# A change to a kernel

A Trainium2 kernel in raw Bass. Each change is traced through the code before it is run; then its result is given, and at the end why.

## The inputs

From the reference program:

~~~python
kernel_name = 'mk_conv_seq_d2_conv_nchw512_r2_399a17'
~~~

The reference program's inputs, by name, type and shape:

~~~text
x: float32 [16, 256, 32, 32]
L0_conv_theta_w: float32 [32, 256]
L0_conv_phi_w: float32 [32, 256]
L0_conv_g_w: float32 [128, 256]
L0_conv_o_w: float32 [256, 128]
L0_conv_gamma: float32 []
L1_conv_inhibition_filter: float32 [27]
~~~

## The kernel

This version passes the check below.

~~~python
from contextlib import ExitStack
import concourse.bass as bass
from concourse import mybir
ALU = mybir.AluOpType
ACT = mybir.ActivationFunctionType
AXIS = mybir.AxisListType
F32 = mybir.dt.float32
F32R = mybir.dt.float32r
P = 128
def attention_then_channel_filter(nc, x, theta_wT, phi_wT, g_wT, o_w, gamma, taps, out, ring):
    B, C, HW = x.shape
    K = theta_wT.shape[1]
    CG = g_wT.shape[1]
    SIDE = 32
    M = HW // 4
    TAPS = taps.shape[1]
    CT = C // P
    MT = M // P
    HALF = HW // 2
    NT = HALF // P
    MH = M // 2
    R_SHIFT = 3 * K
    SHIFT_ROWS = 2 * 2 * NT
    K_AUG = R_SHIFT + SHIFT_ROWS
    REACH = TAPS // 2
    K_EDGE = 3 * 2 * REACH
    EDGE_LOADS = 3 * 2 * 16
    assert HW == SIDE * SIDE and C == 2 * P and CG == P and K == 32 and HALF == 512
    PAIRS = B // 2
    x_v = x.rearrange("b (t p) n -> b p t n", p=P)
    out_v = out.rearrange("b (t p) n -> b p t n", p=P)
    with ExitStack() as ctx:
        def sb(name, shape, dt=F32):
            return ctx.enter_context(nc.sbuf_tensor(name, shape, dt))
        def sem(name):
            return ctx.enter_context(nc.semaphore(name))
        tp_raw = sb("tp_raw", [P, CT, 2, K])
        g_raw = sb("g_raw", [P, CT, P])
        tp_w = sb("tp_w", [P, CT, 4, K], F32R)
        g_hi_w = sb("g_hi_w", [P, CT, CG], F32R)
        g_lo_w = sb("g_lo_w", [P, CT, CG], F32R)
        o_sb = sb("o_sb", [P, CT, CG])
        gamma_sb = sb("gamma_sb", [P, 1])
        taps_sb = sb("taps_sb", [1, TAPS])
        ring_sb = sb("ring_sb", [1, 2 * C])
        band_rev = sb("band_rev", [P, CT, C])
        band = sb("band", [P, CT, C])
        band_hi = sb("band_hi", [P, CT, C], F32R)
        band_lo = sb("band_lo", [P, CT, C], F32R)
        edge_w = sb("edge_w", [K_EDGE, CT * P], F32R)
        w2 = sb("w2", [P, C])
        w2_hi = sb("w2_hi", [P, C], F32R)
        w2_lo = sb("w2_lo", [P, C], F32R)
        ident = sb("ident", [P, P])
        ident_r = sb("ident_r", [P, P], F32R)
        own_tile = sb("own_tile", [SHIFT_ROWS, 2 * NT, P])
        x_raw = sb("x_raw", [P, 2, CT, HW])
        x_hi = sb("x_hi", [P, 2, CT, HW], F32R)
        x_lo = sb("x_lo", [P, 2, CT, HW], F32R)
        x_edge = sb("x_edge", [K_EDGE, 2, CT, HW], F32R)
        theta_aug = sb("theta_aug", [P, 2, HW], F32R)
        phi_aug = sb("phi_aug", [P, 2, M], F32R)
        thetaphi = sb("thetaphi", [2 * K, 2, HALF])
        thetaphi_rest = sb("thetaphi_rest", [2 * K, 2, HALF])
        phi_pool = sb("phi_pool", [K, M])
        g_pool = sb("g_pool", [P, M])
        g_hi = sb("g_hi", [P, M], F32R)
        g_lo = sb("g_lo", [P, M], F32R)
        value_hi = sb("value_hi", [P, 2, MT, C], F32R)
        value_lo = sb("value_lo", [P, 2, MT, C], F32R)
        neg_max = sb("neg_max", [P, 2 * NT])
        exp_sum = sb("exp_sum", [P, 2 * NT])
        shift_parts = sb("shift_parts", [P, 2 * NT, 2], F32R)
        prob = sb("prob", [P, 2, MT, HALF])
        prob_hi = sb("prob_hi", [P, 2, MT, HALF], F32R)
        prob_lo = sb("prob_lo", [P, 2, MT, HALF], F32R)
        y = sb("y", [P, 2, CT, HW])
        psX = ctx.enter_context(nc.psum_tensor("psX", [P, 2, HALF], F32))
        psZ = ctx.enter_context(nc.psum_tensor("psZ", [P, 2, HALF], F32))
        psY = ctx.enter_context(nc.psum_tensor("psY", [P, 2, HALF], F32))
        psV = ctx.enter_context(nc.psum_tensor("psV", [P, 2, HALF], F32))
        scores_ps = [psX, psZ]
        thetaphi_ps = [psY[:, 0, :], psY[:, 1, :]]
        g_ps = [psV[:, 0, :], psY[:, 0, :]]
        value_ps = psV[:, 1, :]
        out_ps = [[psV[:, 1, :], psV[:, 0, :]], [psY[:, 1, :], psV[:, 0, :]]]
        last_out_ps = [out_ps[0], [psY[:, 1, :], psY[:, 0, :]]]
        w2_ps = psV[:, 1, 0:C]
        shift_ps = psZ[0:SHIFT_ROWS, 0, 0:P]
        ln_sum_ps = psZ[:, 1, 0:2 * NT]
        shift_sum_ps = psZ[:, 1, 2 * NT:4 * NT]
        proj_w_loaded = sem("proj_w_loaded")
        g_w_loaded = sem("g_w_loaded")
        g_w_hi_ready = sem("g_w_hi_ready")
        g_w_ready = sem("g_w_ready")
        o_loaded = sem("o_loaded")
        taps_loaded = sem("taps_loaded")
        ring_zeroed = sem("ring_zeroed")
        ring_filled = sem("ring_filled")
        ring_ready = sem("ring_ready")
        ring_stored = sem("ring_stored")
        band_loaded = sem("band_loaded")
        band_ready = sem("band_ready")
        proj_w_hi_ready = sem("proj_w_hi_ready")
        proj_w_ready = sem("proj_w_ready")
        band_parts_ready = sem("band_parts_ready")
        edge_w_loaded = sem("edge_w_loaded")
        w2_done = sem("w2_done")
        w2_scaled = sem("w2_scaled")
        w2_hi_ready = sem("w2_hi_ready")
        w2_ready = sem("w2_ready")
        ident_zeroed = sem("ident_zeroed")
        ident_ready = sem("ident_ready")
        ident_r_ready = sem("ident_r_ready")
        own_tile_ready = sem("own_tile_ready")
        phi_ones_ready = sem("phi_ones_ready")
        x0_loaded = [sem("x0_loaded0"), sem("x0_loaded1")]
        x_loaded = [sem("x_loaded0"), sem("x_loaded1")]
        x_hi_ready = [sem("x_hi_ready0"), sem("x_hi_ready1")]
        x_lo_ready = [sem("x_lo_ready0"), sem("x_lo_ready1")]
        x_edge_loaded = [sem("x_edge_loaded0"), sem("x_edge_loaded1")]
        thetaphi_done = sem("thetaphi_done")
        thetaphi_rest_ready = sem("thetaphi_rest_ready")
        thetaphi_summed = sem("thetaphi_summed")
        theta_hi_ready = sem("theta_hi_ready")
        theta_lo_ready = sem("theta_lo_ready")
        phi_pooled = sem("phi_pooled")
        phi_hi_ready = sem("phi_hi_ready")
        phi_ready = sem("phi_ready")
        g_done = sem("g_done")
        g_pooled = sem("g_pooled")
        g_hi_ready = sem("g_hi_ready")
        g_lo_ready = sem("g_lo_ready")
        value_done = sem("value_done")
        value_hi_ready = sem("value_hi_ready")
        value_lo_ready = sem("value_lo_ready")
        scores_done = sem("scores_done")
        neg_max_ready = sem("neg_max_ready")
        exp_sum_ready = sem("exp_sum_ready")
        ln_sum_ready = sem("ln_sum_ready")
        shift_ready = sem("shift_ready")
        shift_hi_ready = sem("shift_hi_ready")
        shift_parts_ready = sem("shift_parts_ready")
        shift_rows_done = sem("shift_rows_done")
        shift_rows_ready = sem("shift_rows_ready")
        scoresT_done = sem("scoresT_done")
        prob_ready = sem("prob_ready")
        prob_hi_ready = sem("prob_hi_ready")
        prob_lo_ready = sem("prob_lo_ready")
        x_used = sem("x_used")
        out_done = sem("out_done")
        out_evacuated = [[sem(f"out_evacuated{h}{f}") for f in range(CT)] for h in range(2)]
        y_stored = [sem("y_stored0"), sem("y_stored1")]
        block = ctx.enter_context(nc.Block())
        def upto(per_image, i, par, within):
            return i * (2 * per_image) + (par * per_image + within)
        def following(i, par):
            return (i, 1) if par == 0 else (i + 1, 0)
        def over_images(engine, image):
            image(0, 0)
            image(0, 1)
            with engine.Fori(1, PAIRS - 1) as i:
                image(i, 0)
                image(i, 1)
            image(PAIRS - 1, 0)
            image(PAIRS - 1, 1)
        def is_number(i):
            return isinstance(i, int)
        def has_next(i, par):
            return not (is_number(i) and i == PAIRS - 1 and par == 1)
        def has_next_but_one(i, par):
            return not (is_number(i) and i == PAIRS - 1)
        def is_last(i, par):
            return not has_next(i, par)
        def is_first(i, par):
            return is_number(i) and i == 0 and par == 0
        @block.sync
        def _(sp):
            def load(i, par):
                sp.dma_start(x_raw[:, par], x_v[2 * i + par]).then_inc(x_loaded[par], 16)
            sp.dma_start(x_raw[:, 0, :, 0:HALF], x_v[0][:, :, 0:HALF]).then_inc(x0_loaded[0], 16)
            sp.dma_start(tp_raw[:, :, 0, :], theta_wT.rearrange("(t p) k -> p t k", p=P)).then_inc(proj_w_loaded, 16)
            sp.dma_start(tp_raw[:, :, 1, :], phi_wT.rearrange("(t p) k -> p t k", p=P)).then_inc(proj_w_loaded, 16)
            sp.dma_start(x_raw[:, 0, :, HALF:HW], x_v[0][:, :, HALF:HW]).then_inc(x0_loaded[1], 16)
            sp.dma_start(g_raw[:], g_wT.rearrange("(t p) k -> p t k", p=P)).then_inc(g_w_loaded, 16)
            sp.wait_ge(ring_ready, 1)
            sp.dma_start(ring, ring_sb[0:1, :]).then_inc(ring_stored, 16)
            sp.wait_ge(ring_stored, 16)
            for t in range(CT):
                diagonals = bass.AP(tensor=ring.tensor, offset=t * P, ap=[[1, P], [1, C]])
                sp.dma_start(band_rev[:, t, :], diagonals).then_inc(band_loaded, 16)
            load(0, 1)
            def stack_edges(dst, loaded, parts):
                for n, part in enumerate(parts):
                    for e, rows in enumerate((slice(0, REACH), slice(P - REACH, P))):
                        row = (2 * n + e) * REACH
                        sp.dma_start(dst[row:row + REACH].bitcast(F32), part[rows].bitcast(F32)).then_inc(loaded, 16)
            def x_edges(i, par):
                for h in range(2):
                    sp.wait_ge(x_lo_ready[h], upto(1, i, par, 1))
                stack_edges(x_edge[:, par], x_edge_loaded[par], (x_hi[:, par], x_lo[:, par], x_hi[:, par]))
            x_edges(0, 0)
            sp.wait_ge(band_parts_ready, 2)
            hi, lo = (b[:, :, :].rearrange("p t c -> p (t c)")[:, P:P + CT * P] for b in (band_hi, band_lo))
            stack_edges(edge_w[:, :], edge_w_loaded, (hi, hi, lo))
            def image(i, par):
                if has_next(i, par):
                    x_edges(*following(i, par))
                if has_next_but_one(i, par):
                    for h in range(2):
                        sp.wait_ge(x_lo_ready[h], upto(1, i, par, 1))
                    load(i + 1, par)
                if has_next(i, par):
                    sp.wait_ge(out_evacuated[1][1], upto(1, i, par, 1))
                    sp.dma_start(out_v[2 * i + par], y[:, par]).then_inc(y_stored[par], 16)
                else:
                    for h in range(2):
                        for f in range(CT):
                            cols = slice(h * HALF, (h + 1) * HALF)
                            sp.wait_ge(out_evacuated[h][f], upto(1, i, par, 1))
                            sp.dma_start(out_v[2 * i + par][:, f, cols], y[:, par, f, cols]).then_inc(y_stored[par], 16)
            over_images(sp, image)
            sp.wait_ge(y_stored[0], 16 * PAIRS)
            sp.wait_ge(y_stored[1], 16 * (PAIRS - 1 + 4))
        @block.gpsimd
        def _(pool):
            pool.dma_start(o_sb[:], o_w.rearrange("(t p) k -> p t k", p=P)).then_inc(o_loaded, 16)
            pool.dma_start(gamma_sb[:], gamma.partition_broadcast(P)).then_inc(o_loaded, 16)
            nc.gpsimd.memset(ident[:], 0.0).then_inc(ident_zeroed, 1)
            pool.wait_ge(ident_zeroed, 1)
            nc.gpsimd.affine_select(out=ident[:], in_=ident[:], compare_op=ALU.not_equal, fill=1.0, base=0,
                                    pattern=[[-1, P]], channel_multiplier=1).then_inc(ident_ready, 1)
            nc.gpsimd.memset(own_tile[:], 1.0).then_inc(own_tile_ready, 1)
            pool.wait_ge(own_tile_ready, 1)
            nc.gpsimd.affine_select(out=own_tile[:], in_=own_tile[:], compare_op=ALU.is_ge, fill=0.0, base=0,
                                    pattern=[[-2, 2 * NT], [0, P]], channel_multiplier=1).then_inc(own_tile_ready, 1)
            pool.wait_ge(own_tile_ready, 2)
            nc.gpsimd.affine_select(out=own_tile[:], in_=own_tile[:], compare_op=ALU.is_ge, fill=0.0, base=1,
                                    pattern=[[2, 2 * NT], [0, P]], channel_multiplier=-1).then_inc(own_tile_ready, 1)
            pool.wait_ge(band_loaded, CT * 16)
            nc.gpsimd.tensor_copy(band[:], band_rev[:, :, ::-1]).then_inc(band_ready, 1)
            pool.wait_ge(band_ready, 1)
            nc.gpsimd.tensor_copy(band_hi[:], band[:]).then_inc(band_parts_ready, 1)
            pool.wait_ge(band_parts_ready, 1)
            nc.gpsimd.tensor_tensor(band_lo[:], band[:], band_hi[:].bitcast(F32), ALU.subtract).then_inc(band_parts_ready, 1)
            def x_low_of_half_0(i, par):
                cols = slice(0, HALF)
                pool.wait_ge(x_hi_ready[0], upto(1, i, par, 1))
                nc.gpsimd.tensor_tensor(x_lo[:, par, :, cols], x_raw[:, par, :, cols],
                                        x_hi[:, par, :, cols].bitcast(F32), ALU.subtract).then_inc(x_lo_ready[0], 1)
            def prob_low(i, par, h):
                pool.wait_ge(prob_hi_ready, upto(2, i, par, h + 1))
                nc.gpsimd.tensor_tensor(prob_lo[:, h], prob[:, h], prob_hi[:, h].bitcast(F32),
                                        ALU.subtract).then_inc(prob_lo_ready, 1)
            x_low_of_half_0(0, 1)
            pool.wait_ge(w2_scaled, 1)
            pool.wait_ge(w2_hi_ready, 1)
            nc.gpsimd.tensor_tensor(w2_lo[:], w2[:], w2_hi[:].bitcast(F32), ALU.subtract).then_inc(w2_ready, 1)
            def image(i, par):
                if has_next(i, par):
                    for h in range(2):
                        prob_low(i, par, h)
                if has_next_but_one(i, par):
                    x_low_of_half_0(i + 1, par)
            over_images(pool, image)
        @block.scalar
        def _(act):
            nc.scalar.preload_act_table_set("natural_log_exp_and_others")
            act.dma_start(taps_sb[:], taps).then_inc(taps_loaded, 16)
            def x_high(i, par, h):
                cols = slice(h * HALF, (h + 1) * HALF)
                act.wait_ge(x_loaded[par], 16 * (i + par))
                if not is_number(i) or i > 0:
                    act.wait_ge(x_used, upto(2, i, par, h - 3))
                nc.scalar.copy(x_hi[:, par, :, cols], x_raw[:, par, :, cols]).then_inc(x_hi_ready[h], 1)
            def take_thetaphi_rest(i, par, h):
                act.wait_ge(thetaphi_done, upto(2, i, par, h + 1))
                nc.scalar.copy(thetaphi_rest[:, h, :], thetaphi_ps[h][2 * K:4 * K, :]).then_inc(thetaphi_rest_ready, 1)
            def theta_high(i, par, h):
                act.wait_ge(thetaphi_summed, upto(2, i, par, h + 1))
                for rows in (slice(0, K), slice(K, 2 * K)):
                    nc.scalar.copy(theta_aug[rows, par, h * HALF:(h + 1) * HALF],
                                   thetaphi[0:K, h, :]).then_inc(theta_hi_ready, 1)
            def exp_sums(i, par, h):
                act.wait_ge(neg_max_ready, upto(2, i, par, h + 1))
                tiles = scores_ps[h][:, :, :].rearrange("p a (b m) -> p (a b) m", m=M)
                for t in range(NT):
                    col = h * NT + t
                    last = nc.scalar.activation(tiles[:, t, :], tiles[:, t, :], ACT.Exp,
                                                bias=neg_max[:, col:col + 1], accum_out=exp_sum[:, col:col + 1])
                last.then_inc(exp_sum_ready, 1)
            def ln_sums(i, par):
                act.wait_ge(exp_sum_ready, upto(2, i, par, 2))
                nc.scalar.activation(ln_sum_ps, exp_sum[:], ACT.Ln).then_inc(ln_sum_ready, 1)
            def probabilities(i, par, h):
                act.wait_ge(scoresT_done, upto(2, i, par, h + 1))
                nc.scalar.activation(prob[:, h], scores_ps[h][:, :, :], ACT.Exp).then_inc(prob_ready, 1)
            def probabilities_high(i, par, h):
                nc.scalar.activation(prob_hi[:, h], scores_ps[h][:, :, :], ACT.Exp).then_inc(prob_hi_ready, 1)
            def value_high(i, par):
                act.wait_ge(value_done, upto(1, i, par, 1))
                nc.scalar.copy(value_hi[:, par], value_ps.rearrange("p (t c) -> p t c", t=MT)).then_inc(value_hi_ready, 1)
            def out_of_psum(i, par, h, f):
                act.wait_ge(out_done, upto(4, i, par, 2 * h + f + 1))
                if (h, f) == (0, 0) and not (is_number(i) and i == 0):
                    act.wait_ge(y_stored[par], 16 * i)
                bank = (last_out_ps if is_last(i, par) else out_ps)[h][f]
                nc.scalar.copy(y[:, par, f, h * HALF:(h + 1) * HALF], bank).then_inc(out_evacuated[h][f], 1)
            act.wait_ge(x0_loaded[1], 16)
            nc.scalar.copy(x_hi[:, 0, :, HALF:HW], x_raw[:, 0, :, HALF:HW]).then_inc(x_hi_ready[1], 1)
            for h in range(2):
                take_thetaphi_rest(0, 0, h)
            for h in range(2):
                theta_high(0, 0, h)
            for h in range(2):
                x_high(0, 1, h)
            act.wait_ge(w2_done, 1)
            act.wait_ge(o_loaded, 2 * 16)
            nc.scalar.activation(w2[:], w2_ps, ACT.Identity, scale=gamma_sb[:, 0:1]).then_inc(w2_scaled, 1)
            nc.scalar.activation(w2_hi[:], w2_ps, ACT.Identity, scale=gamma_sb[:, 0:1]).then_inc(w2_hi_ready, 1)
            for h in range(2):
                exp_sums(0, 0, h)
            ln_sums(0, 0)
            for h in range(2):
                take_thetaphi_rest(0, 1, h)
            value_high(0, 0)
            theta_high(0, 1, 0)
            def image(i, par):
                ni, npar = following(i, par)
                ahead = has_next(i, par)
                probabilities(i, par, 0)
                if ahead and not is_first(i, par):
                    take_thetaphi_rest(ni, npar, 0)
                probabilities_high(i, par, 0)
                if ahead and not is_first(i, par):
                    take_thetaphi_rest(ni, npar, 1)
                    theta_high(ni, npar, 0)
                if ahead:
                    theta_high(ni, npar, 1)
                probabilities(i, par, 1)
                probabilities_high(i, par, 1)
                if ahead:
                    exp_sums(ni, npar, 0)
                out_of_psum(i, par, 0, 0)
                if ahead:
                    exp_sums(ni, npar, 1)
                    ln_sums(ni, npar)
                out_of_psum(i, par, 1, 0)
                if ahead:
                    value_high(ni, npar)
                if has_next_but_one(i, par):
                    x_high(i + 1, par, 1)
                out_of_psum(i, par, 1, 1)
            over_images(act, image)
        @block.vector
        def _(dve):
            nc.vector.memset(ring_sb[:], 0.0).then_inc(ring_zeroed, 1)
            nc.vector.memset(phi_aug[R_SHIFT:P, :, :].bitcast(F32), 1.0).then_inc(phi_ones_ready, 1)
            dve.wait_ge(taps_loaded, 16)
            dve.wait_ge(ring_zeroed, 1)
            mid = C - 1 - REACH
            nc.vector.tensor_copy(ring_sb[0:1, 0:REACH], taps_sb[0:1, TAPS - REACH:]).then_inc(ring_filled, 1)
            nc.vector.tensor_copy(ring_sb[0:1, mid + C:2 * C - 1], taps_sb[0:1, 0:REACH]).then_inc(ring_filled, 1)
            nc.vector.tensor_copy(ring_sb[0:1, mid:mid + TAPS], taps_sb[0:1, :]).then_inc(ring_filled, 1)
            dve.wait_ge(ring_filled, 3)
            nc.vector.tensor_scalar_add(ring_sb[0:1, C - 1:C], ring_sb[0:1, C - 1:C], 1.0).then_inc(ring_ready, 1)
            dve.wait_ge(proj_w_loaded, 2 * 16)
            nc.vector.tensor_copy(tp_w[:, :, 0:2], tp_raw[:]).then_inc(proj_w_hi_ready, 1)
            dve.wait_ge(proj_w_hi_ready, 1)
            nc.vector.tensor_tensor(tp_w[:, :, 2:4], tp_raw[:], tp_w[:, :, 0:2].bitcast(F32),
                                    ALU.subtract).then_inc(proj_w_ready, 1)
            def x_high(i, par, h):
                cols = slice(h * HALF, (h + 1) * HALF)
                dve.wait_ge(x_loaded[par], 16 * (i + par))
                if not is_number(i) or i > 0:
                    dve.wait_ge(x_used, upto(2, i, par, h - 3))
                nc.vector.tensor_copy(x_hi[:, par, :, cols], x_raw[:, par, :, cols]).then_inc(x_hi_ready[h], 1)
            def x_low_of_half_1(i, par):
                cols = slice(HALF, HW)
                dve.wait_ge(x_hi_ready[1], upto(1, i, par, 1))
                nc.vector.tensor_tensor(x_lo[:, par, :, cols], x_raw[:, par, :, cols], x_hi[:, par, :, cols].bitcast(F32),
                                        ALU.subtract).then_inc(x_lo_ready[1], 1)
            def pool2(dst, src):
                return nc.vector.tensor_reduce(dst.rearrange("p (r c) -> p r c", c=SIDE // 2),
                                               src.rearrange("p (r a c b) -> p r c a b", a=2, b=2, c=SIDE // 2),
                                               AXIS.XY, ALU.max)
            def sum_thetaphi(i, par, h):
                dve.wait_ge(thetaphi_rest_ready, upto(2, i, par, h + 1))
                nc.vector.tensor_tensor(thetaphi[:, h, :], thetaphi_ps[h][0:2 * K, :], thetaphi_rest[:, h, :],
                                        ALU.add).then_inc(thetaphi_summed, 1)
            def theta_low(i, par, h):
                cols = slice(h * HALF, (h + 1) * HALF)
                dve.wait_ge(theta_hi_ready, upto(4, i, par, 2 * h + 2))
                nc.vector.tensor_tensor(theta_aug[2 * K:3 * K, par, cols], thetaphi[0:K, h, :],
                                        theta_aug[0:K, par, cols].bitcast(F32), ALU.subtract).then_inc(theta_lo_ready, 1)
            def pool_phi(i, par, h):
                dve.wait_ge(thetaphi_summed, upto(2, i, par, h + 1))
                pool2(phi_pool[:, h * MH:(h + 1) * MH], thetaphi[K:2 * K, h, :]).then_inc(phi_pooled, 1)
            def split_phi(i, par):
                dve.wait_ge(phi_pooled, upto(2, i, par, 2))
                for rows in (slice(0, K), slice(2 * K, 3 * K)):
                    nc.vector.tensor_copy(phi_aug[rows, par, :], phi_pool[:]).then_inc(phi_hi_ready, 1)
                dve.wait_ge(phi_hi_ready, upto(2, i, par, 2))
                nc.vector.tensor_tensor(phi_aug[K:2 * K, par, :], phi_pool[:], phi_aug[0:K, par, :].bitcast(F32),
                                        ALU.subtract).then_inc(phi_ready, 1)
            def pool_g(i, par, h):
                dve.wait_ge(g_done, upto(2, i, par, h + 1))
                pool2(g_pool[:, h * MH:(h + 1) * MH], g_ps[h]).then_inc(g_pooled, 1)
            def split_g(i, par):
                dve.wait_ge(g_pooled, upto(2, i, par, 2))
                nc.vector.tensor_copy(g_hi[:], g_pool[:]).then_inc(g_hi_ready, 1)
                dve.wait_ge(g_hi_ready, upto(1, i, par, 1))
                nc.vector.tensor_tensor(g_lo[:], g_pool[:], g_hi[:].bitcast(F32), ALU.subtract).then_inc(g_lo_ready, 1)
            def value_low(i, par):
                dve.wait_ge(value_hi_ready, upto(1, i, par, 1))
                nc.vector.tensor_tensor(value_lo[:, par], value_ps.rearrange("p (t c) -> p t c", t=MT),
                                        value_hi[:, par].bitcast(F32), ALU.subtract).then_inc(value_lo_ready, 1)
            def out_of_psum(i, par):
                dve.wait_ge(out_done, upto(4, i, par, 2))
                if not (is_number(i) and i == 0):
                    dve.wait_ge(y_stored[par], 16 * i)
                nc.vector.tensor_copy(y[:, par, 1, 0:HALF], out_ps[0][1]).then_inc(out_evacuated[0][1], 1)
            def prob_low(i, par, h):
                dve.wait_ge(prob_hi_ready, upto(2, i, par, h + 1))
                nc.vector.tensor_tensor(prob_lo[:, h], prob[:, h], prob_hi[:, h].bitcast(F32),
                                        ALU.subtract).then_inc(prob_lo_ready, 1)
            def maxima(i, par, h):
                dve.wait_ge(scores_done, upto(2, i, par, h + 1))
                tiles = scores_ps[h][:, :, :].rearrange("p a (b m) -> p (a b) m", m=M)
                nc.vector.tensor_reduce(neg_max[:, h * NT:(h + 1) * NT], tiles, AXIS.X, ALU.max,
                                        negate=True).then_inc(neg_max_ready, 1)
            def shifts(i, par):
                dve.wait_ge(ln_sum_ready, upto(1, i, par, 1))
                nc.vector.tensor_tensor(shift_sum_ps, neg_max[:], ln_sum_ps, ALU.subtract).then_inc(shift_ready, 1)
                dve.wait_ge(shift_ready, upto(1, i, par, 1))
                nc.vector.tensor_copy(shift_parts[:, :, 0], shift_sum_ps).then_inc(shift_hi_ready, 1)
                dve.wait_ge(shift_hi_ready, upto(1, i, par, 1))
                nc.vector.tensor_tensor(shift_parts[:, :, 1], shift_sum_ps, shift_parts[:, :, 0].bitcast(F32),
                                        ALU.subtract).then_inc(shift_parts_ready, 1)
            def shift_rows(i, par, h):
                dve.wait_ge(shift_rows_done, upto(1, i, par, 1))
                row = shift_ps[:, :].rearrange("q (o n) -> q o n", o=1).broadcast_to([SHIFT_ROWS, NT, P])
                rows = theta_aug[R_SHIFT:K_AUG, par, :].rearrange("q (t n) -> q t n", n=P)
                tiles = slice(h * NT, (h + 1) * NT)
                nc.vector.tensor_tensor(rows[:, tiles, :], row, own_tile[:, tiles, :],
                                        ALU.mult).then_inc(shift_rows_ready, 1)
            dve.wait_ge(ident_ready, 1)
            nc.vector.tensor_copy(ident_r[:], ident[:]).then_inc(ident_r_ready, 1)
            dve.wait_ge(x0_loaded[0], 16)
            nc.vector.tensor_copy(x_hi[:, 0, :, 0:HALF], x_raw[:, 0, :, 0:HALF]).then_inc(x_hi_ready[0], 1)
            for h in range(2):
                cols = slice(h * HALF, (h + 1) * HALF)
                dve.wait_ge(x_hi_ready[h], 1)
                nc.vector.tensor_tensor(x_lo[:, 0, :, cols], x_raw[:, 0, :, cols], x_hi[:, 0, :, cols].bitcast(F32),
                                        ALU.subtract).then_inc(x_lo_ready[h], 1)
            dve.wait_ge(g_w_loaded, 16)
            nc.vector.tensor_copy(g_hi_w[:], g_raw[:]).then_inc(g_w_hi_ready, 1)
            dve.wait_ge(g_w_hi_ready, 1)
            nc.vector.tensor_tensor(g_lo_w[:], g_raw[:], g_hi_w[:].bitcast(F32), ALU.subtract).then_inc(g_w_ready, 1)
            for h in range(2):
                sum_thetaphi(0, 0, h)
                pool_phi(0, 0, h)
            theta_low(0, 0, 0)
            split_phi(0, 0)
            theta_low(0, 0, 1)
            maxima(0, 0, 0)
            pool_g(0, 0, 0)
            maxima(0, 0, 1)
            pool_g(0, 0, 1)
            x_low_of_half_1(0, 1)
            split_g(0, 0)
            shifts(0, 0)
            sum_thetaphi(0, 1, 0)
            dve.wait_ge(own_tile_ready, 3)
            for h in range(2):
                shift_rows(0, 0, h)
            value_low(0, 0)
            def image(i, par):
                ni, npar = following(i, par)
                if not has_next(i, par):
                    for h in range(2):
                        prob_low(i, par, h)
                    out_of_psum(i, par)
                    return
                if not is_first(i, par):
                    sum_thetaphi(ni, npar, 0)
                pool_phi(ni, npar, 0)
                sum_thetaphi(ni, npar, 1)
                pool_phi(ni, npar, 1)
                theta_low(ni, npar, 0)
                split_phi(ni, npar)
                theta_low(ni, npar, 1)
                pool_g(ni, npar, 0)
                for h in range(2):
                    maxima(ni, npar, h)
                pool_g(ni, npar, 1)
                split_g(ni, npar)
                if has_next_but_one(i, par):
                    x_high(i + 1, par, 0)
                out_of_psum(i, par)
                shifts(ni, npar)
                for h in range(2):
                    shift_rows(ni, npar, h)
                if has_next_but_one(i, par):
                    x_low_of_half_1(i + 1, par)
                value_low(ni, npar)
            over_images(dve, image)
        @block.tensor
        def _(pe):
            def three(dst, w_parts, v_parts, first, last):
                (wh, wl), (vh, vl) = w_parts, v_parts
                nc.tensor.matmul(dst, wh, vh, start=first, stop=False)
                nc.tensor.matmul(dst, wh, vl, start=False, stop=False)
                return nc.tensor.matmul(dst, wl, vh, start=False, stop=last)
            def x_parts(par, t, h):
                cols = slice(h * HALF, (h + 1) * HALF)
                return x_hi[:, par, t, cols], x_lo[:, par, t, cols]
            def theta_phi(i, par, h):
                if h == 0 and not is_first(i, par):
                    pe.wait_ge(g_pooled, upto(2, i, par, 0))
                elif h == 1 and (not is_number(i) or i > 0):
                    pe.wait_ge(out_evacuated[1][0], upto(1, i, par, -1))
                elif h == 1 and par == 1:
                    pe.wait_ge(thetaphi_summed, 2)
                cols = slice(h * HALF, (h + 1) * HALF)
                for part, ready in ((x_hi, x_hi_ready), (x_lo, x_lo_ready)):
                    pe.wait_ge(ready[h], upto(1, i, par, 1))
                    for t in range(CT):
                        last = nc.tensor.matmul(thetaphi_ps[h], tp_w[:, t].rearrange("p a k -> p (a k)"),
                                                part[:, par, t, cols], start=part is x_hi and t == 0,
                                                stop=part is x_lo and t == CT - 1)
                last.then_inc(thetaphi_done, 1)
            def g_projection(i, par, h):
                if h == 0 and (not is_number(i) or i > 0):
                    pe.wait_ge(out_evacuated[1][1], upto(1, i, par, -1))
                elif h == 0 and par == 1:
                    pe.wait_ge(g_pooled, 1)
                if h == 1:
                    pe.wait_ge(thetaphi_summed, upto(2, i, par, 1))
                pe.wait_ge(x_lo_ready[h], upto(1, i, par, 1))
                for t in range(CT):
                    last = three(g_ps[h], (g_hi_w[:, t, :], g_lo_w[:, t, :]), x_parts(par, t, h), t == 0, t == CT - 1)
                last.then_inc(g_done, 1)
            def values(i, par):
                if is_first(i, par):
                    pe.wait_ge(w2_ready, 1)
                else:
                    pe.wait_ge(out_evacuated[0][0], upto(1, i, par, 0))
                pe.wait_ge(g_lo_ready, upto(1, i, par, 1))
                for t in range(MT):
                    tile = slice(t * P, (t + 1) * P)
                    last = three(value_ps[:, t * C:(t + 1) * C], (g_hi[:, tile], g_lo[:, tile]),
                                 (w2_hi[:], w2_lo[:]), True, True)
                last.then_inc(value_done, 1)
            def scores(i, par, h):
                pe.wait_ge(theta_lo_ready, upto(2, i, par, h + 1))
                pe.wait_ge(phi_ready, upto(1, i, par, 1))
                if not is_first(i, par):
                    pe.wait_ge(prob_hi_ready, upto(2, i, par, h - 1))
                tiles = scores_ps[h][:, :, :].rearrange("p a (b m) -> p (a b) m", m=M)
                for t in range(NT):
                    n0 = h * HALF + t * P
                    last = nc.tensor.matmul(tiles[:, t, :], theta_aug[0:R_SHIFT, par, n0:n0 + P],
                                            phi_aug[0:R_SHIFT, par, :], start=True, stop=True)
                last.then_inc(scores_done, 1)
            def shifts_to_rows(i, par):
                pe.wait_ge(shift_parts_ready, upto(1, i, par, 1))
                nc.tensor.matmul(shift_ps, shift_parts[:, :, :].rearrange("p t s -> p (t s)"), ident_r[:],
                                 start=True, stop=True).then_inc(shift_rows_done, 1)
            def scores_transposed(i, par, h):
                pe.wait_ge(shift_rows_ready, upto(2, i, par, h + 1))
                for t in range(MT):
                    last = nc.tensor.matmul(scores_ps[h][:, t, :], phi_aug[0:K_AUG, par, t * P:(t + 1) * P],
                                            theta_aug[0:K_AUG, par, h * HALF:(h + 1) * HALF], start=True, stop=True)
                last.then_inc(scoresT_done, 1)
            def bank(i, par, h, f):
                return (last_out_ps if is_last(i, par) else out_ps)[h][f]
            def filter_x(i, par, h, f):
                if is_first(i, par) and (h, f) == (0, 0):
                    pe.wait_ge(band_parts_ready, 2)
                    pe.wait_ge(edge_w_loaded, EDGE_LOADS)
                if (h, f) == (0, 0):
                    pe.wait_ge(value_lo_ready, upto(1, i, par, 1))
                elif (h, f) == (0, 1):
                    if has_next(i, par):
                        pe.wait_ge(g_pooled, upto(2, *following(i, par), 1))
                    else:
                        pe.wait_ge(out_evacuated[1][1], upto(1, i, par, 0))
                elif (h, f) == (1, 0):
                    if has_next(i, par):
                        pe.wait_ge(thetaphi_summed, upto(2, *following(i, par), 2))
                    else:
                        pe.wait_ge(out_evacuated[1][0], upto(1, i, par, 0))
                elif has_next(i, par):
                    pe.wait_ge(out_evacuated[0][1], upto(1, i, par, 1))
                cols = slice(f * P, (f + 1) * P)
                three(bank(i, par, h, f), (band_hi[:, f, cols], band_lo[:, f, cols]), x_parts(par, f, h), True, False)
                if (h, f) == ((1, 0) if is_last(i, par) else (0, 0)):
                    pe.wait_ge(x_edge_loaded[par], EDGE_LOADS * (i + 1))
                other = 1 - f
                last = nc.tensor.matmul(bank(i, par, h, f), edge_w[:, other * P:(other + 1) * P],
                                        x_edge[:, par, other, h * HALF:(h + 1) * HALF], start=False, stop=False)
                if f == CT - 1:
                    last.then_inc(x_used, 1)
            def add_attention(i, par, h, f, tiles=range(MT)):
                pe.wait_ge(prob_lo_ready, upto(2, i, par, h + 1))
                cols = slice(f * P, (f + 1) * P)
                for t in tiles:
                    last = three(bank(i, par, h, f), (value_hi[:, par, t, cols], value_lo[:, par, t, cols]),
                                 (prob_hi[:, h, t, :], prob_lo[:, h, t, :]), False, t == MT - 1)
                if t == MT - 1:
                    last.then_inc(out_done, 1)
            pe.wait_ge(proj_w_ready, 1)
            for h in range(2):
                theta_phi(0, 0, h)
            pe.wait_ge(g_w_ready, 1)
            g_projection(0, 0, 0)
            pe.wait_ge(o_loaded, 2 * 16)
            pe.wait_ge(band_ready, 1)
            for t in range(CT):
                last = nc.tensor.matmul(w2_ps, o_sb[:, t, :], band[:, t, :], start=t == 0, stop=t == CT - 1)
            last.then_inc(w2_done, 1)
            pe.wait_ge(phi_ones_ready, 1)
            for h in range(2):
                scores(0, 0, h)
            g_projection(0, 0, 1)
            g_projection(0, 1, 0)
            for h in range(2):
                theta_phi(0, 1, h)
            values(0, 0)
            pe.wait_ge(ident_r_ready, 1)
            shifts_to_rows(0, 0)
            def image(i, par):
                ni, npar = following(i, par)
                if is_last(i, par):
                    scores_transposed(i, par, 0)
                    filter_x(i, par, 1, 0)
                    scores_transposed(i, par, 1)
                    filter_x(i, par, 0, 0)
                    filter_x(i, par, 0, 1)
                    filter_x(i, par, 1, 1)
                    for f in range(CT):
                        add_attention(i, par, 0, f)
                    for f in range(CT):
                        add_attention(i, par, 1, f)
                    return
                scores_transposed(i, par, 0)
                if not is_first(i, par):
                    theta_phi(ni, npar, 0)
                scores_transposed(i, par, 1)
                if not is_first(i, par):
                    theta_phi(ni, npar, 1)
                    g_projection(ni, npar, 0)
                filter_x(i, par, 0, 0)
                g_projection(ni, npar, 1)
                filter_x(i, par, 1, 0)
                scores(ni, npar, 0)
                add_attention(i, par, 0, 0, range(0, 1))
                scores(ni, npar, 1)
                add_attention(i, par, 0, 0, range(1, MT))
                filter_x(i, par, 0, 1)
                add_attention(i, par, 0, 1)
                add_attention(i, par, 1, 0)
                values(ni, npar)
                filter_x(i, par, 1, 1)
                shifts_to_rows(ni, npar)
                add_attention(i, par, 1, 1)
            over_images(pe, image)
def kernel(x, L0_conv_theta_w, L0_conv_phi_w, L0_conv_g_w, L0_conv_o_w, L0_conv_gamma, L1_conv_inhibition_filter):
    import numpy as np
    import concourse.bacc as bacc
    from concourse.bass_utils import run_bass_kernel_spmd
    x = np.asarray(x)
    B, C, H, W = x.shape
    arrays = {
        "x": np.ascontiguousarray(x).reshape(B, C, H * W),
        "theta_wT": np.ascontiguousarray(np.asarray(L0_conv_theta_w).T),
        "phi_wT": np.ascontiguousarray(np.asarray(L0_conv_phi_w).T),
        "g_wT": np.ascontiguousarray(np.asarray(L0_conv_g_w).T),
        "o_w": np.ascontiguousarray(np.asarray(L0_conv_o_w)),
        "gamma": np.asarray(L0_conv_gamma).reshape(1),
        "taps": np.asarray(L1_conv_inhibition_filter).reshape(1, -1),
    }
    nc = bacc.Bacc("TRN2", target_bir_lowering=False, num_devices=1)
    aps = [nc.dram_tensor(name, a.shape, mybir.dt.from_np(a.dtype), kind="ExternalInput").ap()
           for name, a in arrays.items()]
    out = nc.dram_tensor("out", (B, C, H * W), F32, kind="ExternalOutput").ap()
    ring = nc.dram_tensor("ring", (1, 2 * C), F32, kind="Internal").ap()
    attention_then_channel_filter(nc, *aps, out, ring)
    got = run_bass_kernel_spmd(nc, [arrays], core_ids=[0])
    return got.results[0]["out"].reshape(B, C, H, W)
~~~

## The check

Each version is built for the chip and then run in the instruction-level simulator with its race detector on. The run must end, and the outputs must be finite and agree with the reference within bounds. A version can fail by a data race, a semaphore race, a deadlock, NaN or inf, wrong values, a read of memory that it has not written, or a refusal by the build. The simulator fills memory that was never written with NaN and refuses most reads of bytes that still belong to an earlier tile. The race detector takes semaphore waits and drains, with what follows from them, as order. Queue order serves between TensorE's matmuls and transposes, except in the row-tile case below; on another engine it does not order a compute instruction's write after an earlier compute instruction's read, whatever the distance. It also counts as data races, when nothing orders them, two engines on one PSUM bank and 32-partition quadrant, reads included; two matmuls from different row tiles of one tiling mode into one bank and quadrant; and two Pool instructions in which different Q7 cores both read or both write the same 16 partitions, the cores being counted from each operand's start partition. A wait on an engine's compute instruction covers its earlier compute instructions. Most reads of SBUF or PSUM bytes last written under another tensor's name are refused, padding included.

## Change 1, to the kernel above

~~~diff
--- before.py
+++ after.py
@@ -84,7 +84,8 @@
         g_ps = [psV[:, 0, :], psY[:, 0, :]]
         value_ps = psV[:, 1, :]
         out_ps = [[psV[:, 1, :], psV[:, 0, :]], [psY[:, 1, :], psV[:, 0, :]]]
-        last_out_ps = [out_ps[0], [psY[:, 1, :], psY[:, 0, :]]]
+        last_out_ps = [out_ps[0], [psY[:, 1, :], None]]
+        last_part_ps = [psX[:, 0, 0:M], psX[:, 1, 0:M]]
         w2_ps = psV[:, 1, 0:C]
         shift_ps = psZ[0:SHIFT_ROWS, 0, 0:P]
         ln_sum_ps = psZ[:, 1, 0:2 * NT]
@@ -149,6 +150,9 @@
         prob_lo_ready = sem("prob_lo_ready")
         x_used = sem("x_used")
         out_done = sem("out_done")
+        last_part_done = sem("last_part_done")
+        last_part_evacuated = [sem("last_part_evacuated0"), sem("last_part_evacuated1")]
+        last_part_stored = [sem("last_part_stored0"), sem("last_part_stored1")]
         out_evacuated = [[sem(f"out_evacuated{h}{f}") for f in range(CT)] for h in range(2)]
         y_stored = [sem("y_stored0"), sem("y_stored1")]
         block = ctx.enter_context(nc.Block())
@@ -172,6 +176,8 @@
             return not (is_number(i) and i == PAIRS - 1)
         def is_last(i, par):
             return not has_next(i, par)
+        def last_part(part):
+            return slice(HALF + part * M, HALF + (part + 1) * M)
         def is_first(i, par):
             return is_number(i) and i == 0 and par == 0
         @block.sync
@@ -214,14 +220,18 @@
                     sp.wait_ge(out_evacuated[1][1], upto(1, i, par, 1))
                     sp.dma_start(out_v[2 * i + par], y[:, par]).then_inc(y_stored[par], 16)
                 else:
-                    for h in range(2):
-                        for f in range(CT):
-                            cols = slice(h * HALF, (h + 1) * HALF)
-                            sp.wait_ge(out_evacuated[h][f], upto(1, i, par, 1))
-                            sp.dma_start(out_v[2 * i + par][:, f, cols], y[:, par, f, cols]).then_inc(y_stored[par], 16)
+                    for h, f in ((0, 0), (0, 1), (1, 0)):
+                        cols = slice(h * HALF, (h + 1) * HALF)
+                        sp.wait_ge(out_evacuated[h][f], upto(1, i, par, 1))
+                        sp.dma_start(out_v[2 * i + par][:, f, cols], y[:, par, f, cols]).then_inc(y_stored[par], 16)
+                    sp.wait_ge(last_part_evacuated[0], 1)
+                    cols = last_part(0)
+                    sp.dma_start(out_v[2 * i + par][:, 1, cols], y[:, par, 1, cols]).then_inc(last_part_stored[0], 16)
             over_images(sp, image)
             sp.wait_ge(y_stored[0], 16 * PAIRS)
-            sp.wait_ge(y_stored[1], 16 * (PAIRS - 1 + 4))
+            sp.wait_ge(y_stored[1], 16 * (PAIRS - 1 + 3))
+            for part in range(2):
+                sp.wait_ge(last_part_stored[part], 16)
         @block.gpsimd
         def _(pool):
             pool.dma_start(o_sb[:], o_w.rearrange("(t p) k -> p t k", p=P)).then_inc(o_loaded, 16)
@@ -350,7 +360,13 @@
                     value_high(ni, npar)
                 if has_next_but_one(i, par):
                     x_high(i + 1, par, 1)
-                out_of_psum(i, par, 1, 1)
+                if ahead:
+                    out_of_psum(i, par, 1, 1)
+                else:
+                    act.wait_ge(last_part_done, 2)
+                    nc.scalar.copy(y[:, par, 1, last_part(1)], last_part_ps[1]).then_inc(last_part_evacuated[1], 1)
+                    act.wait_ge(last_part_evacuated[1], 1)
+                    act.dma_start(out_v[2 * i + par][:, 1, last_part(1)], y[:, par, 1, last_part(1)]).then_inc(last_part_stored[1], 16)
             over_images(act, image)
         @block.vector
         def _(dve):
@@ -481,6 +497,8 @@
                     for h in range(2):
                         prob_low(i, par, h)
                     out_of_psum(i, par)
+                    dve.wait_ge(last_part_done, 1)
+                    nc.vector.tensor_copy(y[:, par, 1, last_part(0)], last_part_ps[0]).then_inc(last_part_evacuated[0], 1)
                     return
                 if not is_first(i, par):
                     sum_thetaphi(ni, npar, 0)
@@ -610,6 +628,21 @@
                                  (prob_hi[:, h, t, :], prob_lo[:, h, t, :]), False, t == MT - 1)
                 if t == MT - 1:
                     last.then_inc(out_done, 1)
+            def filter_x_of_last_part(i, par, part):
+                f, other = 1, 0
+                rows, cols = slice(f * P, (f + 1) * P), last_part(part)
+                dst = last_part_ps[part]
+                three(dst, (band_hi[:, f, rows], band_lo[:, f, rows]),
+                      (x_hi[:, par, f, cols], x_lo[:, par, f, cols]), True, False)
+                nc.tensor.matmul(dst, edge_w[:, other * P:(other + 1) * P], x_edge[:, par, other, cols],
+                                 start=False, stop=False)
+            def add_attention_of_last_part(i, par, part):
+                f = 1
+                rows, m_cols = slice(f * P, (f + 1) * P), slice(part * M, (part + 1) * M)
+                for t in range(MT):
+                    last = three(last_part_ps[part], (value_hi[:, par, t, rows], value_lo[:, par, t, rows]),
+                                 (prob_hi[:, 1, t, m_cols], prob_lo[:, 1, t, m_cols]), False, t == MT - 1)
+                last.then_inc(last_part_done, 1)
             pe.wait_ge(proj_w_ready, 1)
             for h in range(2):
                 theta_phi(0, 0, h)
@@ -638,11 +671,14 @@
                     scores_transposed(i, par, 1)
                     filter_x(i, par, 0, 0)
                     filter_x(i, par, 0, 1)
-                    filter_x(i, par, 1, 1)
+                    pe.wait_ge(prob_hi_ready, upto(2, i, par, 1))
+                    for part in range(2):
+                        filter_x_of_last_part(i, par, part)
                     for f in range(CT):
                         add_attention(i, par, 0, f)
-                    for f in range(CT):
-                        add_attention(i, par, 1, f)
+                    add_attention(i, par, 1, 0)
+                    for part in range(2):
+                        add_attention_of_last_part(i, par, part)
                     return
                 scores_transposed(i, par, 0)
                 if not is_first(i, par):
~~~

### Trace

1. The hunks in order.
- `last_out_ps[1][1]` becomes `None`. New `last_part_ps` is `psX[:, 0, 0:M]` and `psX[:, 1, 0:M]`, two banks with 256 fp32 columns each.
- New semaphores: `last_part_done`, `last_part_evacuated[0..1]`, `last_part_stored[0..1]`.
- `last_part(part)` gives columns 512:768 and 768:1024.
- SP stores three blocks plus part 0. The final `y_stored[1]` count changes, and waits on `last_part_stored` are added.
- ACT, last image: a copy of `last_part_ps[1]` into `y` and its own DMA replace `out_of_psum(1,1)`.
- DVE, last image: a copy of `last_part_ps[0]` into `y`.
- PE gains `filter_x_of_last_part` and `add_attention_of_last_part`.
- PE, last image: one wait on `prob_hi_ready`, and the new calls replace `filter_x(1,1)` and `add_attention(1,1)`.

Below, N = 2·PAIRS, and the last image has i = PAIRS−1, par = 1, index N−1.

2. Can PE overwrite psX while ACT still reads it? `scores_ps[0]` is psX. Its last readers are `probabilities(i,par,0)` and `probabilities_high(i,par,0)`.
- `prob_hi_ready` rises twice per image, all from ACT in h order.
- The new wait is `upto(2,i,1,1)` = 4i+3. Earlier images give 2(N−1) = 4i+2, so 4i+3 is exactly the h=0 `probabilities_high` of the last image.
- A wait on that instruction covers ACT's earlier `probabilities` and `exp_sums`.
- DVE's `maxima` read of psX precedes `shift_rows`, which `scores_transposed` waits for through `shift_rows_ready`.
- The earlier PE writes by `scores_transposed(i,par,0)` are on the same queue. They use rows 0:112 (K_AUG = 96+16), the new ones rows 0:128 or, for the edge matmul, `K_EDGE` rows, all from partition 0.
Both banks are free at that wait.

3. Can that wait block forever? ACT's `probabilities(0)` needs `scoresT_done` at 4i+3, issued first in PE's last image. With `ahead` false, no other wait stands between it and `probabilities_high(0)`. The count arrives.

4. Accumulation bits. The Trainium skill, "PSUM — Partial Sum Buffer", states that a first matmul clears the written-bits of its whole 2 KiB bank on the quadrants it writes, so two groups open at once that both begin with such a first matmul must not share a bank and quadrant.
- psX is `[P, 2, HALF]` fp32, 2048 bytes per index, so part 0 and part 1 sit in different banks.
- Each starts with `three(..., True, False)`, adds the edge matmul, then six attention matmuls ending with `stop` at t = 1.
- The matmuls between go to psV bank 1, psV bank 0 and psY bank 1.
Nothing else starts a group in psX.

5. Waits that leave with `filter_x(i,par,1,1)` on the last image. The branch `elif has_next` was false there, so it had no bank wait.
- `x_hi`/`x_lo` half 1: written under `x_hi_ready[1]`/`x_lo_ready[1]`, which `theta_phi(last,1)` awaited one image earlier.
- `x_edge[:, par, 0, cols]`: `filter_x(1,0)` still waits `x_edge_loaded[par]` ≥ 96(i+1) earlier in the same image.
- `band_hi`, `band_lo` and `edge_w` were awaited on the first image.
- One `x_used` increment goes. The highest `x_used` wait is `x_high(PAIRS−1, 1, 1)` at 4(PAIRS−1)+2−2 = 2(N−2), met by image N−3. The lost increment is never counted.

6. Waits that leave with `add_attention(i,par,1,1)`: `prob_lo_ready` at `upto(2,i,par,2)`.
- The kept `add_attention(i,par,1,0)` makes the same wait directly before the new calls, so `prob_lo[:,1]` (DVE on the last image) is complete.
- `prob_hi[:,1]` follows, because `prob_low` waited for `prob_hi_ready`.
- `value_hi` and `value_lo` are covered by `filter_x(0,0)`'s `value_lo_ready` wait.
- The fourth `out_done` increment goes. The remaining waits are `upto(4,i,par,·)` with 1, 2 and 3, met by (0,0), (0,1) and (1,0) in PE order.

7. Is `None` ever used? `bank(…,1,1)` on the last image is no longer called on PE, and ACT calls `out_of_psum(1,1)` only `if ahead`. The uses of `out_evacuated[1][1]`:
- `filter_x(0,1)` waits `upto(1,i,par,0)` = N−1, which images 0..N−2 supply.
- `g_projection` waits N−2 at most.
- SP waits for it only under `has_next`.
None of them needs the missing N-th increment.

8. Values. The old block was channels f = 1, columns 512:1024.
- Part p takes x columns 512+256p.. with `band[:, 1, 128:256]` and `edge_w[:, 0:128]` against `x_edge[:, par, 0, cols]`, matching `other = 1 - f`.
- `prob[:, h, t, :]` has 512 columns for the positions of half h, so `m_cols` 256p:256p+256 of h = 1 are positions 512+256p.., the same as `last_part(p)`.
- Shapes are [128,128] against [128,256], and [78,128] against [78,256], into [128,256].
The two parts tile the old block exactly.

9. Evacuation against bank collisions. The same skill page counts any two engines on one bank and quadrant.
- `last_part_done` = 1 fires on the last matmul of part 0. DVE then reads psX bank 0 while PE writes only bank 1.
- ACT waits for 2 and reads bank 1 after PE's final matmul. DVE may still be in bank 0, which is a different bank.
- Both increments come from PE, in order, so each wait has one meeting increment.
- DVE's read of bank 0 is ordered after ACT's `probabilities_high(0)` through PE's wait in step 2. ACT's read of bank 1 follows DVE's old `maxima` the same way.

10. Writes into `y[:, 1, 1, 512:1024]` against the store of image N−3 from the same slot.
- DVE's `out_of_psum` waits `y_stored[par]` ≥ 16i just before the new copy.
- ACT made that wait in `out_of_psum(0,0)`.
- Can new increments meet 16i ambiguously? SP's first last-image store needs `out_evacuated[0][0]`, which follows ACT's wait. These first stores and waits keep their old order, and the added DMAs use other semaphores.
- The two new copies write disjoint columns, also disjoint from (0,1) at 0:512 and from (1,0) at f = 0.

11. Stores.
- SP waits `last_part_evacuated[0]` before reading part 0.
- ACT waits `last_part_evacuated[1]` on its own copy before `act.dma_start`, so the same-engine read is ordered. The Trainium skill, "DMA: Bandwidth & Descriptors", lists ACT as an HWDGE issuer for a plain copy, and source and destination are both F32.
- The DRAM regions are (f0, 0:512), (f1, 0:512), (f0, 512:1024), (f1, 512:768) and (f1, 768:1024). They are disjoint and cover the image.
- `y_stored[1]` ends at 16(PAIRS−1) whole-image stores plus 3×16, equal to the new constant. Each `last_part_stored` gets one DMA of 16 and SP waits for both.

12. Resources. Five semaphores are added to roughly 78 named ones, against the 256 on the core, of which some are reserved. No SBUF or PSUM tensor is added. The new views read psX under its own name, in columns PE has just written.

13. Weighing. No count disagrees, no wait lacks its increment, and no cycle forms, since PE's tail depends only on ACT's probabilities and DVE's `prob_low`, which precede the new waits on those engines. The riskiest new access is PE's write into both psX banks after ACT's reads. It is closed by `pe.wait_ge(prob_hi_ready, upto(2, i, par, 1))`. The remaining risk is the detector's handling of the 78-row edge matmul beside full-height matmuls. All start at partition 0 inside one bank's group, so no second row tile is involved. The version is expected to pass.

Verdict before the run: it passes the check (chance of passing: 90 in 100).

### Result

The version passed the check. It also gave the right result on a Trainium2 chip.

## Why change 1 passed

A near version failed with a data race:

~~~text
PsumBankConflict: PSUM bank conflict (core 0): DVE READ(psY) and the earlier PE WRITE(psY) both use PSUM bank 4, partitions 0-31, and nothing orders them: the earlier instruction is PE instruction #1276 and engine DVE is only synchronized with PE instructions through #1266.
Prior Instruction I-1659 :  PE Matmult out=[dt.float32@psY_set+256:[[1024, 128], [1, 256]]] in=[dt.float32r@prob_hi_set+1792:[[2048, 128], [1, 256]], dt.float32r@value_lo_set+896:[[1024, 128], [1, 128]]] start_tensor_calc=False stop_tensor_calc=True tile_size=(128, 128) tile_position=(0, 0)  update:S[last_part_done]++1
[cut]
~~~

From that version to this one (the hunks that bear on the fault; one other is left out):

~~~diff
--- before.py
+++ after.py
@@ -85,5 +85,6 @@
         value_ps = psV[:, 1, :]
         out_ps = [[psV[:, 1, :], psV[:, 0, :]], [psY[:, 1, :], psV[:, 0, :]]]
-        last_out_ps = [out_ps[0], [psY[:, 1, :], psY[:, 0, :]]]
+        last_out_ps = [out_ps[0], [psY[:, 1, :], None]]
+        last_part_ps = [psX[:, 0, 0:M], psX[:, 1, 0:M]]
         w2_ps = psV[:, 1, 0:C]
         shift_ps = psZ[0:SHIFT_ROWS, 0, 0:P]
@@ -498,5 +499,5 @@
                     out_of_psum(i, par)
                     dve.wait_ge(last_part_done, 1)
-                    nc.vector.tensor_copy(y[:, par, 1, last_part(0)], last_out_ps[1][1][:, 0:M]).then_inc(last_part_evacuated[0], 1)
+                    nc.vector.tensor_copy(y[:, par, 1, last_part(0)], last_part_ps[0]).then_inc(last_part_evacuated[0], 1)
                     return
                 if not is_first(i, par):
@@ -631,5 +632,5 @@
                 f, other = 1, 0
                 rows, cols = slice(f * P, (f + 1) * P), last_part(part)
-                dst = bank(i, par, 1, f)[:, part * M:(part + 1) * M]
+                dst = last_part_ps[part]
                 three(dst, (band_hi[:, f, rows], band_lo[:, f, rows]),
                       (x_hi[:, par, f, cols], x_lo[:, par, f, cols]), True, False)
@@ -640,5 +641,5 @@
                 rows, m_cols = slice(f * P, (f + 1) * P), slice(part * M, (part + 1) * M)
                 for t in range(MT):
-                    last = three(bank(i, par, 1, f)[:, m_cols], (value_hi[:, par, t, rows], value_lo[:, par, t, rows]),
+                    last = three(last_part_ps[part], (value_hi[:, par, t, rows], value_lo[:, par, t, rows]),
                                  (prob_hi[:, 1, t, m_cols], prob_lo[:, 1, t, m_cols]), False, t == MT - 1)
                 last.then_inc(last_part_done, 1)
@@ -671,11 +672,12 @@
                     filter_x(i, par, 0, 0)
                     filter_x(i, par, 0, 1)
-                    filter_x_of_last_part(i, par, 0)
+                    pe.wait_ge(prob_hi_ready, upto(2, i, par, 1))
+                    for part in range(2):
+                        filter_x_of_last_part(i, par, part)
                     for f in range(CT):
                         add_attention(i, par, 0, f)
                     add_attention(i, par, 1, 0)
-                    add_attention_of_last_part(i, par, 0)
-                    filter_x_of_last_part(i, par, 1)
-                    add_attention_of_last_part(i, par, 1)
+                    for part in range(2):
+                        add_attention_of_last_part(i, par, part)
                     return
                 scores_transposed(i, par, 0)
~~~

The change lets DVE evacuate part 0 while PE still accumulates part 1, so it could most easily break on PSUM banks. The deciding rule comes from the Trainium skill, "PSUM — Partial Sum Buffer": two engines on one bank and quadrant collide even at disjoint columns, and trn2 raises an error. The line `last_part_ps = [psX[:, 0, 0:M], psX[:, 1, 0:M]]` gives each part its own 2 KiB bank, so after `dve.wait_ge(last_part_done, 1)` PE writes only the other bank.

The near version kept both parts in `psY[:, 0, :]`. Its DVE copy read `last_out_ps[1][1][:, 0:M]` after the same wait, which orders DVE only through PE #1266. The message's I-1659 writes `psY_set+256` and increments `last_part_done`, so it is part 1's final matmul, #1276: one `filter_x_of_last_part` (4 matmuls) plus 6 attention matmuls make the gap of 10. The message is cut before naming the DVE read, but that copy is the only DVE instruction after the wait that reaches #1266. Message and skill page agree.

Moving to psX needs ACT's reads finished; `pe.wait_ge(prob_hi_ready, upto(2, i, par, 1))` supplies that (a version without it: not run). Separate banks also keep part 1's starting matmul from clearing part 0's written-bits. The chip run gave the right result.

The trace in hindsight. Step 9 decided it: "DVE then reads psX bank 0 while PE writes only bank 1", the property the near version lacked. Step 13 ranked the `prob_hi_ready` wait as riskiest; the near run points at the bank split instead.

Step 12 is false in "roughly 78 named ones": the passing kernel declares 71 (55 single, 12 in six pairs, 4 in `out_evacuated`), so 76 after the change, still under 256. The other counts hold: 4i+3, 96(i+1), 2(N−2), 16(PAIRS−1+3).

The pass settles step 13's doubt over the `K_EDGE`-row edge matmul beside full-height ones. The 78 rows in steps 8 and 13 follow from the 27 taps in the printed inputs: the code gives `K_EDGE = 3 * 2 * REACH` with `REACH = TAPS // 2`.

To carry over. When a PSUM output is split so that one part is evacuated while PE still accumulates the next, check that the parts lie in different banks or quadrants, since disjoint columns do not separate them. Check also that a newly borrowed bank has a wait on its last reader.
